# A change to a kernel

A Trainium2 kernel in raw Bass. Each change is traced through the code before it is run; then its result is given, and at the end why.

## The inputs

From the reference program:

~~~python
kernel_name = 'mk_decoder_postln_d1_seqx_r8_9d1c9c'
~~~

The reference program's inputs, by name, type and shape:

~~~text
x: float32 [4, 256, 512]
ctx_4096: float32 [4, 1601, 512]
mask_1x1xSxS2_ff0: float32 [1, 1, 256, 1601]
L0_attn_w_gate: float32 [1376, 512]
L0_attn_w_up: float32 [1376, 512]
L0_attn_w_down: float32 [512, 1376]
L0_xattn_Wq: float32 [4096, 512]
L0_xattn_Wk: float32 [1024, 512]
L0_xattn_Wv: float32 [1024, 512]
L0_xattn_Wo: float32 [512, 4096]
L0_xattn_q_norm_w: float32 [128]
L0_xattn_k_norm_w: float32 [128]
L0_ffn_route_w: float32 [8, 512]
L0_ffn_A: float32 [8, 16, 512]
L0_ffn_Bw: float32 [8, 512, 16]
~~~

## The kernel

This version passes the check below. Parts that the changes do not touch are left out, as marked.

~~~python
from contextlib import ExitStack
from dataclasses import dataclass
import concourse.bass as bass
from concourse import mybir
from concourse.alu_op_type import AluOpType as ALU
ACT = mybir.ActivationFunctionType
F32 = mybir.dt.float32
BF16 = mybir.dt.bfloat16
F32R = mybir.dt.float32r
U32 = mybir.dt.uint32
P = 128
B, S, D = 4, 256, 512
KV = 1601
I = 1376
H, G, HD = 32, 8, 128
E, R = 8, 16
# ... lines 17 to 43 left out
def done(step):
    return AHEAD + 1 + step
# ... lines 46 to 59 left out
    def done(self, ins):
        self.n += 1
        ins.then_inc(self.sem, 1)
    def wait(self, behind=0):
# ... lines 64 to 66 left out
class Chip:
    def __init__(self, nc, ctx):
        self.nc, self.ctx, self.sems, self.small_at = nc, ctx, {}, AT_SMALL
        self.psum = ctx.enter_context(nc.psum_tensor("banks", [P, 8, 512], F32))
# ... lines 71 to 77 left out
    def at(self, name, shape, place, dt=F32):
        return self.nc.alloc_sbuf_tensor_at(name, shape, dt, offset=SBUF_START + 4 * place)
    def small(self, name, shape, dt=F32):
# ... lines 81 to 99 left out
def gate_and_up(chip, abs_s, xT, WgT, WuT, pS, keys):
    sem, psum, raw = chip.sem, chip.psum, chip.raw
# ... lines 102 to 117 left out
    g_ps, u_ps = psum[:, 0:GB, 0:GW], psum[:, GB:2 * GB, 0:GW]
# ... lines 119 to 203 left out
    def tensor(pe):
        pe.wait_ge(pads, 4)
        with pe.Fori(0, TT // 2) as i:
            for s in range(2):
                t = 2 * i + s
                pe.wait_ge(x_lo_done, done(t))
                for m, free, ready in ((0, s_done, g_done), (1, p_done, u_done)):
                    pe.wait_ge(free, done(t - 1))
                    for c in range(CT):
                        pe.wait_ge(w_lo_done, CT * m + c + 1)
                        for b in range(GB):
                            w = slice(b * GW, (b + 1) * GW)
                            last = product(pe, psum[:, GB * m + b, 0:GW], x_hi[:, s, c], x_lo[:, s, c],
# ... lines 217 to 230 left out
def key_banks(chip, s):
    return chip.psum[:, 2 * s:2 * s + 2, :].rearrange("p b n -> p (b n)")
# ... lines 233 to 242 left out
def keys_and_values(chip, abs_s, k_sb, WkT, WvT, ctxT, kS, vS, down):
    sem, psum = chip.sem, chip.psum
# ... lines 245 to 293 left out
    v_ps = psum[:, v_bank:v_bank + NB, :].rearrange("p b n -> p (b n)")
    BODY = 2 * RING
# ... lines 296 to 365 left out
    def scalar(act):
# ... lines 367 to 410 left out
        act.copy(v_sb[:, s % 2, 0:512], psum[:, v_bank, :]).then_inc(v_half_sb, 1)
# ... lines 412 to 414 left out
        act.copy(v_sb[:, s % 2, 512:N], psum[:, v_bank + 1, :]).then_inc(v_sb_done, 1)
# ... lines 416 to 497 left out
        def project(i, s, which, out, blocks=range(NB), first=False):
# ... lines 499 to 544 left out
def down_and_norm(chip, keep, x1T_hi, x1T_lo, x, WdT, pS, x1S, k_sb, queries):
    sem, psum, ident = chip.sem, chip.psum, chip.ident
# ... lines 547 to 572 left out
    def hT_ps(s):
        return psum[:, 3 * s:3 * s + 3, :].rearrange("p b n -> p (b n)")[:, 0:GN]
    def y_ps(s):
        return psum[:, 6 + s, :]
# ... lines 577 to 718 left out
        before, per_trip, trips = own.n, 6, (LAST - FIRST + 1) // 2
# ... lines 720 to 797 left out
def queries(chip, x1T_hi, x1T_lo, WqT, qn, kn, qS, attention):
    sem, psum, ident = chip.sem, chip.psum, chip.ident
    HG = H // G
    W = HG * HD
    BODY = 2 * TT
    TRIPS = G // 2
    LAG = 3
# ... lines 805 to 833 left out
    def upcoming(i, s):
        if not last_trip(i) or s + LAG < TT:
            return s + LAG
        return s + LAG - 1 if TT <= s + LAG - 1 < BODY else None
# ... lines 838 to 883 left out
    def squares(act, i, s):
# ... lines 885 to 887 left out
        for h in range(HG):
            last = act.activation(square[:, s % 2, h * HD:(h + 1) * HD], psum[:, bank(i, s), h * HD:(h + 1) * HD],
# ... lines 890 to 894 left out
    def scalar(act):
        def step(i, s):
            ahead = upcoming(i, s)
            if ahead is not None:
                squares(act, i, ahead)
# ... lines 900 to 903 left out
        for s in range(1, LAG):
            squares(act, 0, s)
        steps(act, step)
    def split_lo(dve, i, r, c):
        dve.wait_ge(w_hi_done, done(CT * (2 * i + r) + c))
        dve.tensor_tensor(w_lo[r][:, c], w_raw[:, r, c], w_hi[r][:, c].bitcast(F32), ALU.subtract
                          ).then_inc(w_lo_done, 1)
    def split_first_lo(dve):
        dve.wait_ge(wn_in, 32)
        dve.scalar_tensor_tensor(w_qk[:], wn[:, 0:1], -float(HD) ** -0.5, wn[:, 1:2], ALU.mult, ALU.mult
                                 ).then_inc(w_qk_done, 1)
        for c in range(CT):
            split_lo(dve, 0, 0, c)
    def vector(dve):
        def norm(i, s):
            n = BODY * i + s
            dve.wait_ge(rstd_done, done(n))
            dve.wait_ge(qT_done, done(n - 4))
            dve.tensor_tensor(q_sb[:, s % 4].rearrange("p (h d) -> p h d", h=HG),
                              psum[:, bank(i, s)].rearrange("p (h d) -> p h d", h=HG),
                              rstd[:, s % TT].unsqueeze(2).to_broadcast((P, HG, HD)), ALU.mult
                              ).then_inc(q_sb_done, 1)
        def turned(i, s):
            n = BODY * i + s
            dve.wait_ge(qT_done, done(n))
            dve.wait_ge(qT_out[s % 4], landed(BODY // 4 * i + s // 4 - 1))
            dve.tensor_scalar(qT_sb[:, s % 4], psum[:, bank(i, s)], w_qk[:, 0:1], None, ALU.mult
                              ).then_inc(qT_sb_done, 1)
        def step(i, s):
            if 1 <= s % TT <= CT and not last_group(i, s):
                split_lo(dve, i + s // TT, 1 - s // TT, s % TT - 1)
            norm(i, s)
            if last_trip(i):
                attention.early["vector"](dve, s - TT)
            turned(i, s)
        dve.wait_ge(w_qk_done, 1)
        steps(dve, step)
    def project(pe, i, s):
        i, s = (i + 1, s - BODY) if s >= BODY else (i, s)
        r, t = s // TT, s % TT
        pe.wait_ge(qT_sb_done, done(BODY * i + s - (4 if last_group(i, s) else TT)))
        for c in range(CT):
            if t == 0:
                pe.wait_ge(w_lo_done, done(CT * (2 * i + r) + c))
            at = slice(t * P, (t + 1) * P)
            last = product(pe, psum[:, bank(i, s)], x1T_hi[:, c, at], x1T_lo[:, c, at], w_hi[r][:, c], w_lo[r][:, c],
                           c == 0, c == CT - 1)
        last.then_inc(q_done, 1)
    def tensor(pe):
        def step(i, s):
            ahead = upcoming(i, s)
            if ahead is not None:
                project(pe, i, ahead)
            pe.wait_ge(q_sb_done, done(BODY * i + s))
            for h in range(HG):
                last = pe.transpose(psum[:, bank(i, s), h * P:(h + 1) * P], q_sb[:, s % 4, h * HD:(h + 1) * HD], ident)
            last.then_inc(qT_done, 1)
            if last_trip(i):
                attention.early["tensor"](pe, s - TT)
        project(pe, 0, 2)
        pe.wait_ge(sem("x1T_lo_done"), done(TT - 1))
        steps(pe, step)
    def open_counts(eng, which):
        if which == "sync":
            begin_dma(eng, *w_in, *qT_out)
        if which == "gpsimd":
            begin(eng, var_done, rstd_done)
        if which == "scalar":
            begin(eng, w_hi_done, ssq_done)
        if which == "vector":
            begin(eng, w_lo_done, q_sb_done, qT_sb_done)
        if which == "tensor":
            begin(eng, q_done, qT_done)
    return Stage(sync, gpsimd, scalar, vector, tensor, {
        "open": open_counts, "first_loads": first_loads, "norm_weights": norm_weights, "project": project,
        "split_first_hi": split_first_hi, "split_first_lo": split_first_lo, "squares": squares})
def attention(chip, mask, qS, kS, vS, oS, output):
    sem, psum, ident, raw = chip.sem, chip.psum, chip.ident, chip.raw
    ITEMS = B * G
    UNITS = 2 * ITEMS
    QT = 4
    QW = QT * P
    SB, SW = 4, 402
# ... lines 987 to 993 stand in the diff
    TRIPS = UNITS // BODY
    AT = {0: 1, 2: 2, 5: 3, 10: 0}
    INVERT_AT = {0: 0, 3: 1, 5: 2, 8: 3}
    BY_VECTOR = sorted((at + 1 + LAG) % NT for at in AT)
    BY_SCALAR = [kt for kt in range(NT) if kt not in BY_VECTOR]
    assert NT * BODY % RING == 0 and KP >= KV + KV % 2
    ends = [0, KP, KP + NT * HD, KP + NT * HD + 2 * QW]
    k_raw, v_raw, q_raw = (raw[:, a:b] for a, b in zip(ends, ends[1:]))
    minus_mask = chip.at("minus_mask", [P, S // P, KP], AT_ABS)
    p_sb = [chip.at("p_even", [P, QT, KP], AT_ABS + S // P * KP), chip.at("p_odd", [P, QT, KP], AT_R1)]
    def pair(name, n, *places):
        return [chip.at(f"{name}{s}", [P, n], place, F32R) for s, place in enumerate(places)]
    k_hi = pair("k_hi", KP, AT_C, AT_R0)
    k_lo = pair("k_lo", KP, AT_C + KP, AT_R0 + KP)
    q_hi = pair("q_hi", 2 * QW, AT_C + 2 * KP, AT_R0 + 2 * KP)
    q_lo = pair("q_lo", 2 * QW, AT_C + 2 * KP + 2 * QW, 48416)
    v_hi = pair("v_hi", NT * HD, 44704, 49440)
    v_lo = pair("v_lo", NT * HD, 46752, AT_R1 + QT * KP)
    pT_hi = chip.at("pT_hi", [P, RING, QW], AT_R1 + 2 * CT * T, F32R)
    pT_lo = chip.at("pT_lo", [P, RING, QW], AT_R1 - RING * QW, F32R)
    o_sb = chip.at("o_sb", [P, 2, QW], 51104)
    t_min = chip.small("t_min", [P, 2 * QT])
# ... lines 1016 to 1022 stand in the diff
    v_hi_done, v_lo_done = sem("v_hi_done"), sem("v_lo_done")
    s_done = sem("s_done_a")
    t_done, e_done, inv_done, p_done = sem("t_done"), sem("e_done"), sem("inv_done"), sem("p_done_a")
    pT_done, pT_lo_done = sem("pT_done"), sem("pT_lo_done")
    pT_hi_act, pT_hi_dve = sem("pT_hi_act"), sem("pT_hi_dve")
    pv_done = sem("pv_done")
    o_done = sem("o_done")
    o_out = [sem(f"o_out{s}") for s in range(2)]
    pool_passed, dve_passed = sem("pool_passed_a"), sem("dve_passed_a")
    o_ps = psum[:, SB + TB, :]
    def banked(ap):
        return ap.rearrange("p (b n) -> p b n", b=SB)
    def rows(kt):
        return P if kt < NT - 1 else KR
    def schedule(eng, position):
        with eng.Fori(0, TRIPS - 1) as i:
            for u in range(BODY):
                for kt in range(NT):
                    position(i, u, kt)
        for u in range(BODY):
            for kt in range(NT):
                position(TRIPS - 1, u, kt)
    def last_trip(i):
        return isinstance(i, int) and i == TRIPS - 1
    def exists(i, u):
        return u < BODY or not last_trip(i)
    def scored(u, kt):
        return (u + 1, AT[kt]) if AT[kt] else (u + 2, 0)
    def transposed(u, kt):
        return (u, kt + LAG) if kt + LAG < NT else (u + 1, kt + LAG - NT)
    def tile(i, u, j):
        return QT * (BODY * i + u) + j
    def key_step(i, u, kt):
        return NT * (BODY * i + u) + kt
    def share_step(i, u, kt, share):
        return len(share) * (BODY * i + u) + share.index(kt)
    KQ = [(k_raw, k_hi, k_lo, slice(0, KP // 2)), (k_raw, k_hi, k_lo, slice(KP // 2, KP)),
          (q_raw, q_hi, q_lo, slice(0, 2 * QW))]
    V = [(v_raw, v_hi, v_lo, slice(0, NT * HD // 2)), (v_raw, v_hi, v_lo, slice(NT * HD // 2, NT * HD))]
    SPLIT_AT = {1: 0, 4: 1, 9: 2}
    def splits(i, u, kt, kq, v):
        if kt not in SPLIT_AT:
            return
        if u % 2 and not last_trip(i):
            kq(2 * i + u // 2 + 2, u // 2 % 2, SPLIT_AT[kt])
        if not u % 2 and SPLIT_AT[kt] < len(V) and not (last_trip(i) and u):
            v(2 * i + u // 2 + 1, (u // 2 + 1) % 2, SPLIT_AT[kt])
    def load_kq(sp, item):
        sp.dma_start(k_raw[:, 0:KV], kS[item % G, :, bass.ds(item // G * KV, KV)]).then_inc(k_in, 16)
        sp.dma_start(q_raw, qS[item]).then_inc(q_in, 16)
    def load_v(sp, item):
        sp.dma_start(v_raw[:, 0:(NT - 1) * HD].rearrange("p (t d) -> p t d", d=HD),
                     vS[bass.ds(item // G * KV, KV - KR), bass.ds(item % G * HD, HD)
                        ].rearrange("(t p) d -> p t d", p=P)).then_inc(v_in, 16)
    def load_last_v(sp, item):
        sp.dma_start(v_raw[0:KR, (NT - 1) * HD:NT * HD],
                     vS[bass.ds(item // G * KV + (KV - KR), KR), bass.ds(item % G * HD, HD)]
                     ).then_inc(v_in, 16)
    def first_loads(sp):
        load_kq(sp, 0)
        for r in range(S // P):
            sp.dma_start(minus_mask[:, r, 0:KV], mask[r * P:(r + 1) * P, :]).then_inc(mask_in, 16)
        load_v(sp, 0)
    def last_v(sp):
        sp.wait_ge(pads, 3)
        load_last_v(sp, 0)
    def sync(sp):
        def load_next_kq(item):
            sp.wait_ge(kq_lo, done(len(KQ) * item - 1))
            load_kq(sp, item)
        def load_next_v(item):
            sp.wait_ge(v_lo_done, done(len(V) * item - 1))
            load_v(sp, item)
            load_last_v(sp, item)
        def position(i, u, kt):
            if kt == 1 and not last_trip(i):
                if u % 2:
                    load_next_v(2 * i + u // 2 + 2)
                else:
                    load_next_kq(2 * i + u // 2 + 2)
# ... lines 1103 to 1108 left out
            if kt == NT - 1:
# ... lines 1110 to 1131 left out
    def early_gpsimd(pool, s):
        if s == -2:
# ... lines 1134 to 1138 left out
            pool.memset(v_raw[P // 2:P, (NT - 1) * HD:NT * HD], 0.0).then_inc(pads, 1)
# ... lines 1140 to 1150 left out
    def gpsimd(pool):
        def position(i, u, kt):
            if kt in INVERT_AT and exists(i, u + 1):
# ... lines 1154 to 1167 left out
    def split_v_hi(act, item, slot, n):
        raw, hi, _, at = V[n]
        act.wait_ge(v_in, landed(2 * item + 1))
        act.wait_ge(pv_done, done(NT * 2 * (item - 1) - 1))
# ... lines 1172 to 1179 left out
        if s == -1:
            act.wait_ge(pads, 3)
            for n in range(len(KQ)):
                split_kq_hi(act, 0, 0, n)
        if 2 <= s < 6:
            exp(act, 0, 0, s - 2)
        if s in (6, 7):
            split_v_hi(act, 0, 0, s - 6)
        if s == 7:
            exp(act, 0, 1, 0)
    def scalar(act):
        def split_p(i, u, kt):
            if kt in BY_VECTOR:
                return
            m, n = NT * u + kt, key_step(i, u, kt)
            act.wait_ge(pT_done, done(n))
            act.wait_ge(pv_done, done(n - RING))
            act.copy(pT_hi[0:rows(kt), m % RING], t_bank(m)[0:rows(kt)]).then_inc(pT_hi_act, 1)
        def kq(item, slot, n):
            split_kq_hi(act, item, slot, n)
        def v(item, slot, n):
            split_v_hi(act, item, slot, n)
        def position(i, u, kt):
            if exists(i, transposed(u, kt)[0]):
                split_p(i, *transposed(u, kt))
            if kt == NT - 1:
                act.wait_ge(pv_done, done(key_step(i, u, kt)))
                act.wait_ge(o_out[u % 2], landed(BODY * i + u // 2 * 2 - 1))
                act.copy(o_sb[:, u % 2], o_ps).then_inc(o_done, 1)
            if kt in AT and exists(i, scored(u, kt)[0]):
                exp(act, i, *scored(u, kt))
            splits(i, u, kt, kq, v)
            if last_trip(i) and u >= BODY - 2:
                output.early["scalar"](act, u - BODY, kt)
        for kt in range(LAG):
            split_p(0, 0, kt)
        for n in range(len(KQ)):
            split_kq_hi(act, 1, 1, n)
        schedule(act, position)
    def subtract_mask(dve, i, u, j, spare=0):
        n = QT * (u % 2) + j
        wait_apart(dve, s_done, done(tile(i, u, j)), dve_passed)
        dve.tensor_tensor_reduce(banked(p_sb[u % 2][:, j]), psum[:, 0:SB, 0:SW],
                                 banked(minus_mask[:, j % 2]), 1.0, 3.4028235e38, ALU.add, ALU.min, t_min[:, n:n + 1]
                                 ).then_inc(t_done, 1)
    def invert(dve, i, u, j):
        n = QT * (u % 2) + j
        dve.wait_ge(e_done, done(tile(i, u, j)))
        dve.reciprocal(p_inv[:, n:n + 1], p_sum[:, n:n + 1]).then_inc(inv_done, 1)
    def early_vector(dve, s):
        if s == 0:
            for n in range(1, len(KQ)):
                raw, hi, lo, at = KQ[n]
                dve.wait_ge(kq_hi, done(n))
                dve.tensor_tensor(lo[0][:, at], raw[:, at], hi[0][:, at].bitcast(F32), ALU.subtract).then_inc(kq_lo, 1)
        if s == 1:
            dve.wait_ge(mask_in, 16 * (S // P))
            dve.tensor_scalar(minus_mask[:, 0, 0:KV], minus_mask[:, 0, 0:KV], -1.0, None, ALU.mult
                              ).then_inc(mask_done, 1)
        if s == 2:
            dve.wait_ge(mask_done, 2)
            dve.wait_ge(pads, 3)
        if 1 < s <= 5:
            subtract_mask(dve, 0, 0, s - 2)
        if 2 < s <= 6:
            invert(dve, 0, 0, s - 3)
        if s == 7:
            subtract_mask(dve, 0, 1, 0)
    def vector(dve):
        def split_p(i, u, kt):
            m, n = NT * u + kt, key_step(i, u, kt)
            if kt in BY_VECTOR:
                dve.wait_ge(pT_done, done(n))
                dve.wait_ge(pv_done, done(n - RING))
                dve.tensor_copy(pT_hi[0:rows(kt), m % RING], t_bank(m)[0:rows(kt)]).then_inc(pT_hi_dve, 1)
                dve.wait_ge(pT_hi_dve, done(share_step(i, u, kt, BY_VECTOR)))
            else:
                dve.wait_ge(pT_hi_act, done(share_step(i, u, kt, BY_SCALAR)))
            dve.tensor_tensor(pT_lo[0:rows(kt), m % RING], t_bank(m)[0:rows(kt)],
                              pT_hi[0:rows(kt), m % RING].bitcast(F32), ALU.subtract).then_inc(pT_lo_done, 1)
# ... lines 1260 to 1268 stand in the diff
        for kt in range(LAG):
            split_p(0, 0, kt)
        schedule(dve, position)
    def score(pe, i, u, j):
        slot, q = u // 2 % 2, slice(QW * (u % 2) + P * j, QW * (u % 2) + P * (j + 1))
        if j == 0 and u % 2 == 0:
            pe.wait_ge(kq_lo, done(len(KQ) * (2 * i + u // 2 + 1) - 1))
        pe.wait_ge(t_done, done(tile(i, u, j) - 1))
        for b in range(SB):
            k = slice(SW * b, SW * (b + 1))
            last = product(pe, psum[:, b, 0:SW], q_hi[slot][:, q], q_lo[slot][:, q],
                           k_hi[slot][:, k], k_lo[slot][:, k], True, True)
        last.then_inc(s_done, 1)
    def early_tensor(pe, s):
        if s == 1:
            pe.wait_ge(sem("qT_sb_done"), done(TT * (G - 1) - 1))
        if 1 <= s < 5:
            score(pe, 0, 0, s - 1)
        if s == 6:
            score(pe, 0, 1, 0)
    def tensor(pe):
        def transpose_p(i, u, kt):
# ... lines 1291 to 1297 stand in the diff
            last.then_inc(pT_done, 1)
        def weigh_values(i, u, kt):
            m, n, slot = NT * u + kt, key_step(i, u, kt), u // 2 % 2
            r, d = rows(kt), slice(HD * kt, HD * (kt + 1))
            if kt == 0:
                pe.wait_ge(v_lo_done, done(len(V) * (2 * i + u // 2 + 1) - 1))
                pe.wait_ge(o_done, done(BODY * i + u - 1))
            pe.wait_ge(pT_lo_done, done(n))
# ... lines 1306 to 1316 stand in the diff
        schedule(pe, position)
    def open_counts(eng, which):
        if which == "sync":
            begin_dma(eng, k_in, q_in, v_in, *o_out)
        if which == "gpsimd":
            begin(eng, v_lo_done, p_done)
        if which == "scalar":
            begin(eng, kq_hi, v_hi_done, e_done, pT_hi_act, o_done)
        if which == "vector":
            begin(eng, kq_lo, t_done, inv_done, pT_hi_dve, pT_lo_done)
        if which == "tensor":
            begin(eng, s_done, pT_done, pv_done)
    return Stage(sync, gpsimd, scalar, vector, tensor, {
        "open": open_counts, "first_loads": first_loads, "last_v": last_v, "gpsimd": early_gpsimd,
        "scalar": early_scalar, "vector": early_vector, "tensor": early_tensor})
def wait_attention_stored(eng, chip):
    for s in range(2):
        eng.wait_ge(chip.sem(f"o_out{s}"), landed(B * H // 2 - 1))
def output_and_experts(chip, oS, x1S, WoT, AT, routeT, BwT, out):
    sem, psum, ident, raw = chip.sem, chip.psum, chip.ident, chip.raw
    QUADS = H // 4
    JOINT = 2 * QUADS
    STEPS = TT * QUADS
    WR, OR = 3, 4
    W = 4 * P
    RING = 3
    LEAD = RING - 1
    w_raw = raw[:, 0:WR * 2 * D].rearrange("p (r h n) -> p r h n", r=WR, h=2)
    o_raw = raw[:, WR * 2 * D:WR * 2 * D + OR * W].rearrange("p (r n) -> p r n", r=OR)
    QUAD_AT = (AT_C, AT_C + 8 * D, AT_ABS, AT_ABS + 8 * D, AT_ABS + 16 * D, 25104, 25104 + 8 * D, 25104 + 16 * D)
    w_hi = [chip.at(f"wo_hi{c}", [P, 4, D], QUAD_AT[c], F32R) for c in range(QUADS)]
    w_lo = [chip.at(f"wo_lo{c}", [P, 4, D], QUAD_AT[c] + 4 * D, F32R) for c in range(QUADS)]
    o_hi = chip.at("o_hi", [P, RING, W], 22032, F32R)
    o_lo = chip.at("o_lo", [P, RING, W], 22032 + RING * W, F32R)
    y1_sb = chip.at("y1_sb", [P, 2, D], 18048)
    y2_sb = chip.at("y2_sb", [P, 2, D], 18048 + 2 * D)
    x2_sb = chip.at("x2_sb", [P, 2, D], 18048 + 4 * D)
    wh_sb = chip.at("wh_sb", [P, 2, E * R], 18048 + 6 * D)
    whT_sb = chip.at("whT_sb", [P, 2, P], 18048 + 6 * D + 2 * P)
    expert_in = chip.at("expert_in", [P, CT, E * R + E], 37392)
    expert_out = chip.at("expert_out", [P, D], 37392 + CT * (E * R + E))
    x1_sb = chip.at("x1_in", [P, 2, D], 47264)
    x2T_sb = chip.at("x2T_sb", [P, 2, D], 47264 + 2 * D)
    out_sb = chip.at("out_sb", [P, 2, D], 47264 + 4 * D)
    stats = chip.small("stats", [P, 2, TT, 6])
    mv = chip.small("mv", [P, 2, TT, 2])
    rstd = chip.small("rstd_f", [P, 2, TT])
    rank = chip.small("rank", [P, E])
    best = chip.small("best", [P, TT])
    ranked = chip.small("ranked", [P, TT, E])
    first = chip.small("first", [P, TT])
    route = chip.small("route", [P, TT, E])
    w_in = [sem(f"wo_in{s}") for s in range(WR)]
    o_in = [sem(f"o_in{s}") for s in range(OR)]
    x1_in, expert_loaded, consts = [sem(f"x1_in{s}") for s in range(2)], sem("expert_loaded"), sem("consts")
    w_hi_done, w_lo_done = sem("wo_hi_done"), sem("wo_lo_done")
    o_hi_done, o_lo_done = sem("o_hi_done"), sem("o_lo_done")
    step_done = sem("step_done")
    chain = sem("chain_f")
    mv_done = [sem(f"mv_done_f{k}") for k in range(2)]
    rstd_done = [sem(f"rstd_done_f{k}") for k in range(2)]
    x2_done = sem("x2_done")
    x2T_done, x2T_sb_done, h_done, wh_done = sem("x2T_done"), sem("x2T_sb_done"), sem("h_done_f"), sem("wh_done")
    whT_done, whT_sb_done, f_done = sem("whT_done"), sem("whT_sb_done"), sem("f_done")
    out_done, out_out = sem("out_done"), [sem(f"out_out{s}") for s in range(2)]
    SUM, NORM, TURN, LOGITS, TURN_BACK, EXPERT, END = range(7)
    def summed(t):
        return JOINT if t < 2 else JOINT + (t - 1) * QUADS
    def phase(n, t):
        return n - summed(t) - (2 if t == 1 else 0)
    def y_bank(t):
        return psum[:, t % 3, :]
    x2T_ps, h_ps, whT_ps, f_ps = (psum[:, 3 + k, :] for k in range(4))
    SLOTS = range(STEPS + END + 1)
    def tile(n):
        return (n % 2, n // 2) if n < JOINT else (n // QUADS, n % QUADS)
    def load_w(sp, n):
        sp.dma_start(w_raw[:, n % WR], cols(WoT)[:, 2 * n:2 * n + 2, :]).then_inc(w_in[n % WR], 16)
    def load_o(sp, n):
        t, c = tile(n)
# ... lines 1397 to 1404 left out
    def sync(sp):
        for s in range(2):
            sp.wait_ge(sem(f"x1_out{s}"), landed(TT // 2 - 1))
        for n in SLOTS:
            if n == 2:
                sp.dma_start(expert_in[:, :, 0:E * R], cols(AT)).then_inc(expert_loaded, 16)
# ... lines 1411 to 1575 left out
def decoder_layer(nc, x, xT, ctxT, mask, WgT, WuT, WdT, WqT, WkT, WvT, WoT, qn, kn, routeT, AT, BwT, out):
# ... lines 1577 to 1582 left out
    with ExitStack() as whole:
# ... lines 1584 to 1588 left out
        output = output_and_experts(chip, oS, x1S, WoT, AT, routeT, BwT, out)
# ... lines 1590 to 1647 left out
def kernel(x, ctx_4096, mask_1x1xSxS2_ff0, L0_attn_w_gate, L0_attn_w_up, L0_attn_w_down, L0_xattn_Wq, L0_xattn_Wk,
# ... lines 1649 to 1652 left out
    def transposed(a, rows):
        return np.ascontiguousarray(np.asarray(a).reshape(rows, -1).T)
    x = np.asarray(x).reshape(T, D)
    arrays = {
# ... lines 1657 to 1670 left out
        "AT": transposed(L0_ffn_A, E * R),
# ... lines 1672 to 1680 left out
~~~

## The check

Each version is built for the chip and then run in the instruction-level simulator with its race detector on. The run must end, and the outputs must be finite and agree with the reference within bounds. A version can fail by a data race, a semaphore race, a deadlock, NaN or inf, wrong values, a read of memory that it has not written, or a refusal by the build. The simulator fills memory that was never written with NaN and refuses most reads of bytes that still belong to an earlier tile.

## Change 1, to the kernel above

~~~diff
--- before.py
+++ after.py
@@ -987,7 +987,7 @@
     KP = SB * SW
     NT = (KV + P - 1) // P
     KR = KV - (NT - 1) * P
-    LAG = 3
+    LAG = 2
     TB = 3
     RING = 4
     BODY = 4
@@ -1016,7 +1016,10 @@
     p_sum = chip.small("p_sum", [P, 2 * QT])
     p_inv = chip.small("p_inv", [P, 2 * QT])
     def t_bank(m):
-        return psum[:, SB + m % (NT * BODY) % TB, :]
+        turn = m % (NT * BODY)
+        return psum[:, SB + (1 if turn == NT * BODY - 1 else turn % TB), :]
+    def t_bank_last(m):
+        return {NT * BODY - 1: 2, 0: 4, 1: 2, 2: 4}.get(m % (NT * BODY), TB)
     mask_in, k_in, q_in, v_in = (sem(name) for name in ("mask_in", "k_in", "q_in", "v_in"))
     pads, mask_done = sem("pads_a"), sem("mask_done")
     kq_hi, kq_lo = sem("kq_hi"), sem("kq_lo")
@@ -1260,9 +1263,12 @@
         def position(i, u, kt):
             if kt in INVERT_AT and exists(i, u + 1):
                 invert(dve, i, u + 1, INVERT_AT[kt])
+            turned_first = (NT * u + kt) % 2 or AT.get(kt) == 0
+            if turned_first and exists(i, transposed(u, kt)[0]):
+                split_p(i, *transposed(u, kt))
             if kt in AT and exists(i, scored(u, kt)[0]):
                 subtract_mask(dve, i, *scored(u, kt))
-            if exists(i, transposed(u, kt)[0]):
+            if not turned_first and exists(i, transposed(u, kt)[0]):
                 split_p(i, *transposed(u, kt))
             if last_trip(i) and u >= BODY - 2:
                 output.early["vector"](dve, u - BODY, kt)
@@ -1291,7 +1297,7 @@
             m, n = NT * u + kt, key_step(i, u, kt)
             if kt == 0:
                 pe.wait_ge(p_done, done(tile(i, u, QT - 1)))
-            pe.wait_ge(pT_lo_done, done(n - 1 if m % (NT * BODY) == 0 else n - TB))
+            pe.wait_ge(pT_lo_done, done(n - t_bank_last(m)))
             for j in range(QT):
                 last = pe.transpose(t_bank(m)[0:rows(kt), P * j:P * (j + 1)],
                                     p_sb[u % 2][:, j, P * kt:P * kt + rows(kt)], ident)
@@ -1306,11 +1312,19 @@
             product(pe, o_ps, v_hi[slot][0:r, d], v_lo[slot][0:r, d], pT_hi[0:r, m % RING], pT_lo[0:r, m % RING],
                     kt == 0, kt == NT - 1).then_inc(pv_done, 1)
         def position(i, u, kt):
-            if kt in AT and exists(i, scored(u, kt)[0]):
-                score(pe, i, *scored(u, kt))
+            m = NT * u + kt
+            def scores():
+                if kt in AT and exists(i, scored(u, kt)[0]):
+                    score(pe, i, *scored(u, kt))
+            if AT.get(kt) != 0:
+                scores()
+            if m % 2 == 0:
+                for ahead in (transposed(u, kt), transposed((m + 1) // NT, (m + 1) % NT)):
+                    if exists(i, ahead[0]):
+                        transpose_p(i, *ahead)
+            if AT.get(kt) == 0:
+                scores()
             weigh_values(i, u, kt)
-            if exists(i, transposed(u, kt)[0]):
-                transpose_p(i, *transposed(u, kt))
         pe.wait_ge(sem("qT_sb_done"), done(TT * G - 1))
         for kt in range(LAG):
             transpose_p(0, 0, kt)
~~~

### Trace

1. The diff, hunk by hunk.
- `LAG = 2`: changes `transposed`, the prologue loops and `BY_VECTOR`.
- `t_bank`: turn 51 moves from bank 4 to bank 5. `t_bank_last` is new.
- Vector `position`: `split_p` may precede `subtract_mask`.
- `transpose_p`: the `pT_lo_done` wait becomes `done(n - t_bank_last(m))`.
- Tensor `position`: transposes are issued in pairs at even m, before `weigh_values`. At kt = 10 the scores follow the transposes.

2. Constants. NT = 13, KR = 65, KP = 1608, TB = 3, RING = 4, BODY = 4, so a trip has 52 steps. `BY_VECTOR` becomes {3, 5, 8, 13 % 13 = 0}, sorted [0, 3, 5, 8], with nine steps left for scalar. Both assertions hold: 52 % 4 = 0 and 1608 >= 1602. Does `share_step` still match increment order? Vector splits steps in ascending order and scalar does the same, so the vector increments come at kt 0, 3, 5, 8 with indices 0 to 3. The prologue covers 0 (vector) and 1 (scalar), and the body starts at 2. This closes.

3. Banks. Turns 47 to 55 give 6, 4, 5, 6, 5, 4, 5, 6, 4. Previous users:
- turn 51 (bank 5): step 49, distance 2;
- turn 0 (bank 4): step 48, distance 4;
- turn 1 (bank 5): step 51, distance 2;
- turn 2 (bank 6): step 50, distance 4;
- turn 3 (bank 4): turn 0, distance 3, and 3 thereafter.

The dictionary says 2, 4, 2, 4 and TB, which agrees. On the first trip these give `done(-4)`, `done(-1)` and `done(-2)`. The `begin` counts are left out, but `split_v_hi` for item 0 already waits for `done(-27)`, which no increment precedes. No earlier transpose occupies those banks then, and `pe.wait_ge(sem("qT_sb_done"), done(TT * G - 1))` precedes the first one.

4. Does `pT_lo_done` prove that both readers left the bank? The low split waits for `pT_hi_act` or `pT_hi_dve` of its step, then reads the bank and increments. Hence it follows the high copy. A new transpose therefore never meets ACT or DVE in its bank. The Trainium skill's PSUM page makes any two engines on one bank and quadrant a collision, reads included. High and low reads of one step are ordered by the same wait. Scores use banks 0 to 3 and `o_ps` is bank 7, so neither touches banks 4 to 6.

5. Coverage of transposes. The prologue issues 0 and 1. Position 0 issues 2 and 3, position 2 issues 4 and 5, position 10 issues 12 and 13, and position 50 issues 52 and 53. The body has 52 positions, an even number, so the next trip starts with 54 and 55. In the last trip position 48 issues 50 and 51, and position 50 is stopped by `exists(i, 4)`. Each step is transposed once and in order, so `pT_done` counts match `done(n)`. At position 50, `transposed((m + 1) // NT, (m + 1) % NT)` is `transposed(3, 12)` = (4, 1), which is right.

6. Does a new score overwrite probabilities that are still needed? At kt = 10 `subtract_mask(u + 2, 0)` writes `p_sb[u % 2][:, 0]`, and the transpose of (u, 12) reads it.
- u even: m is even. PE issues (u, 12) and (u + 1, 0), then the scores.
- u odd: m is odd. PE issued (u, 12) at kt = 9.

On DVE `turned_first` is true at kt = 10, so the low split of (u, 12) comes first. It waits for `pT_hi_act`, and scalar made that copy after `pT_done`. The overwrite is therefore ordered by semaphores, not only by PE order.

7. Can the reordered engines wait in a cycle? Write T, L and W for transpose, low split and value product.
- Even m, kt in {0, 2, 5}: PE does score, T(m+2), T(m+3), W(m). DVE does subtract, then L(m+2). The order matches.
- Odd m with a score: DVE does L(m+2) first, and T(m+2) was issued at m - 1. ACT's high copy also comes before its exp.
- Even m, kt = 10: PE does T, T, score; DVE does L, subtract. The order matches.
- T(m+3) ordinarily waits for L(m), which DVE did at m - 2 after T(m), also of position m - 2.
- T(51) at position 48 waits for L(49), DVE position 47. Its transpose came at position 46 and its ring slot needs `pv_done` of 45.
- T(53) at position 50 waits for L(51), DVE position 49, before the subtract there. T(51) came at 48, and W(47) has been issued.
- T(55) at the next position 0 waits for L(52), whose slot needs W(48).

None depends on a later PE instruction.

8. Does the earlier wait on `p_done` block? For u even, (u + 1, 0) is now transposed at kt = 10 before the score of (u + 2, 0). Its last tile is scored at kt = 5, exponentiated at ACT kt = 5 and inverted at DVE kt = 8. None needs the kt = 10 score. The Pool body is left out, but its visible trigger `kt in INVERT_AT` also falls at kt = 8. For u odd the wait is at kt = 11.

9. Rings and output. The high split of n waits for `pv_done` of n - 4 in both engines, and the low split follows it, so `pT_hi` and `pT_lo` slots are not overwritten under W(n - 4). At kt = 12 ACT copies (u + 1, 1) before waiting for W(m). For m even PE issues that transpose just ahead of W(m); for m odd it was issued at m - 1. The next unit's W at kt = 0 waits for `o_done`. Meanwhile the transposes ahead of it need only low splits such as L(m) of kt = 0, which DVE makes itself after `pv_done` of four steps back. This closes.

10. Accumulation. Transposes and scores between the `o_ps` products write other banks. The Trainium skill says that `first_mm` clears only the bank containing the output, so the sum in bank 7 survives. Operands and their dtypes are unchanged.

11. Last trip. `output.early` runs at the end of ACT and DVE positions, and its body is left out. It may reuse buffers of finished units. The transposes of unit 2 now finish by kt = 10 of that unit instead of kt = 9, and ACT's copy of (2, 12) comes before the early call at kt = 10. An early write at kt = 9 into `p_even` would be exposed; the printed lines show none.

12. Weighing. The riskiest new access is the kt = 10 overwrite of `p_sb`, closed by `turned_first` with the split's `pT_hi_act` wait. The shortened bank reuse at turn 51 is closed by `t_bank_last` = 2. No cycle or unmatched count was found. The remaining doubt is the unseen early output. The forecast is a pass.

Verdict before the run: it passes the check (chance of passing: 85 in 100).

### Result

The version passed the check. It also gave the right result on a Trainium2 chip.

## Why change 1 passed

A near version failed with a data race:

~~~text
RaceCondition: Single-core race (core 0)
WRITE(p_even_93) without proper synchronization with prior op READ(p_even_93) which is PE instruction #5027, but this WRITE is only synchronized with PE instructions through #5026.
Prior Instruction I-7996 :  PE Matmult wait:S[pT_lo_done]>=R[PE_tmp_7963] out=[dt.float32@banks_set+2048:[[4096, 65], [1, 128]]] in=[dt.float32@ident_49_set:[[128, 128], [1, 128]], dt.float32@p_even_93_set+1536:[[6432, 128], [1, 65]]] start_tensor_calc=True stop_tensor_calc=True is_transpose=True tile_size=(128, 128) tile_position=(0, 0) 
[cut]
~~~

From that version to this one:

~~~diff
--- before.py
+++ after.py
@@ -1264,10 +1264,10 @@
             if kt in INVERT_AT and exists(i, u + 1):
                 invert(dve, i, u + 1, INVERT_AT[kt])
-            second = (NT * u + kt) % 2
-            if second and exists(i, transposed(u, kt)[0]):
+            turned_first = (NT * u + kt) % 2 or AT.get(kt) == 0
+            if turned_first and exists(i, transposed(u, kt)[0]):
                 split_p(i, *transposed(u, kt))
             if kt in AT and exists(i, scored(u, kt)[0]):
                 subtract_mask(dve, i, *scored(u, kt))
-            if not second and exists(i, transposed(u, kt)[0]):
+            if not turned_first and exists(i, transposed(u, kt)[0]):
                 split_p(i, *transposed(u, kt))
             if last_trip(i) and u >= BODY - 2:
@@ -1314,10 +1314,15 @@
         def position(i, u, kt):
             m = NT * u + kt
-            if kt in AT and exists(i, scored(u, kt)[0]):
-                score(pe, i, *scored(u, kt))
+            def scores():
+                if kt in AT and exists(i, scored(u, kt)[0]):
+                    score(pe, i, *scored(u, kt))
+            if AT.get(kt) != 0:
+                scores()
             if m % 2 == 0:
                 for ahead in (transposed(u, kt), transposed((m + 1) // NT, (m + 1) % NT)):
                     if exists(i, ahead[0]):
                         transpose_p(i, *ahead)
+            if AT.get(kt) == 0:
+                scores()
             weigh_values(i, u, kt)
         pe.wait_ge(sem("qT_sb_done"), done(TT * G - 1))
~~~

The riskiest place is kt = 10 of an even unit. There `scored(u, 10)` is (u + 2, 0), so `subtract_mask` writes row 0 of `p_sb[u % 2]`. With `LAG = 2`, the same position has the transposes of (u, 12), which read that row.

The near version issued the score first on PE, and at even m its DVE did the subtract before `split_p`. The subtract's `s_done` wait therefore covered PE only through the score.

The message fits unit 0. The read starts at column 1536 = 12 × 128 of row 0 and spans 65 columns, so kt = 12 and j = 0. Its output at 2048 = 4 × 512 is bank 4, where `t_bank` puts m = 12. The message does not name the writer; it is likely `subtract_mask` of (2, 0). PE #5026 is likely the score's last product, and #5027 is the transpose behind it.

Now `if AT.get(kt) == 0:` puts the score after both transposes, so `s_done` follows the reads. `turned_first` also puts DVE's split of (u, 12) ahead of the subtract. That split waits for `pT_hi_act`, whose copy waited for `pT_done`.

For odd u, (u, 12) is transposed already at kt = 9. The deciding rule, that a write must be synchronized with an earlier read, is in the message.

The trace in hindsight. Step 6 decided it: it found the row shared by the kt = 10 overwrite and the (u, 12) transposes, for both parities of u, and closed it by the semaphore chain. The near version's message points at that place.

Recounted, the bank distances 2, 4, 2, 4 and 3, the pairing of transposes and the waits of step 7 hold. 

Step 11 rested on the left-out body of `output.early`, and step 8 partly on the left-out Pool body; the simulator pass settles both doubts for the checker. The chip run is separate evidence and reports only a right result.

To carry over. When a shorter lag moves transposes into the position that scores the next user of their source rows, check for both parities of the step that the overwriting engine's wait covers the last transpose, and not just the score issued ahead of it.
